# A change to a kernel

A Trainium2 kernel in raw Bass. Each change is traced through the code before it is run; then its result is given, and at the end why.

## The inputs

From the reference program:

~~~python
kernel_name = 'mk_seq_preln_d1_jaxref_r4_b99a35'
_drawn_inputs = setup_inputs
def setup_inputs(seed: int=0):
    np.random.seed(seed)
    _w = jnp.asarray
    def _L0_attn_setup():
        import jax, jax.numpy as jnp
        import numpy as np
        DIM, H, KV, HD, WIN = (256, 16, 4, 64, 128)
        EPS = 1e-06
        def rmsnorm(x, w, eps=EPS):
            return x * jax.lax.rsqrt(jnp.mean(x * x, axis=-1, keepdims=True) + eps) * w
        key = jax.random.key(seed)
        ks = jax.random.split(key, 7)
        B, T = (4, 512)
        s = 0.02
        return {'x': jax.random.normal(ks[0], (B, T, DIM), dtype=jnp.float32), 'wq': jax.random.normal(ks[1], (H * HD, DIM), dtype=jnp.float32) * s, 'wk': jax.random.normal(ks[2], (KV * HD, DIM), dtype=jnp.float32) * s, 'wv': jax.random.normal(ks[3], (KV * HD, DIM), dtype=jnp.float32) * s, 'wo': jax.random.normal(ks[4], (DIM, H * HD), dtype=jnp.float32) * s, 'q_norm_w': jnp.ones((HD,), dtype=jnp.float32), 'k_norm_w': jnp.ones((HD,), dtype=jnp.float32)}
    _L0_attn_in = _L0_attn_setup()
    def _L0_ffn_setup():
        import jax, jax.numpy as jnp
        import numpy as np
        key = jax.random.key(seed)
        ks = jax.random.split(key, 5)
        B, S, D_in, D_out, E, R = (4, 256, 256, 256, 8, 16)
        x = jax.random.normal(ks[0], (B, S, D_in), dtype=jnp.float32)
        weight = jax.random.normal(ks[1], (D_out, D_in), dtype=jnp.float32) / np.sqrt(D_in)
        gate_w = jax.random.normal(ks[2], (E, D_in), dtype=jnp.float32) / np.sqrt(D_in)
        lora_U = jax.random.normal(ks[3], (E, R, D_in), dtype=jnp.float32) / np.sqrt(D_in)
        lora_V = jax.random.normal(ks[4], (E, D_out, R), dtype=jnp.float32) / np.sqrt(R)
        return {'x': x, 'weight': weight, 'gate_w': gate_w, 'lora_U': lora_U, 'lora_V': lora_V}
    _L0_ffn_in = _L0_ffn_setup()
    _d = {'L0_attn_x': _L0_attn_in['x'], 'L0_attn_wq': _L0_attn_in['wq'], 'L0_attn_wk': _L0_attn_in['wk'], 'L0_attn_wv': _L0_attn_in['wv'], 'L0_attn_wo': _L0_attn_in['wo'], 'L0_attn_q_norm_w': _L0_attn_in['q_norm_w'], 'L0_attn_k_norm_w': _L0_attn_in['k_norm_w'], 'L0_ffn_weight': _L0_ffn_in['weight'], 'L0_ffn_gate_w': _L0_ffn_in['gate_w'], 'L0_ffn_lora_U': _L0_ffn_in['lora_U'], 'L0_ffn_lora_V': _L0_ffn_in['lora_V']}
    _x0 = _d['L0_attn_x']
    _d['L0_attn_x'] = jax.random.normal(jax.random.fold_in(jax.random.key(seed), 1), (32, 512, 256), dtype=_x0.dtype)
    del _x0
    return _d
def setup_inputs(seed=0):
    import zlib
    import numpy as np
    out = dict(_drawn_inputs(seed))
    spreads = {'L0_attn_q_norm_w': (1.0, 0.6), 'L0_attn_k_norm_w': (1.0, 0.6)}
    factors = {'L0_ffn_gate_w': 3.823}
    for name, (base, spread) in spreads.items():
        noise = np.random.default_rng([zlib.crc32(name.encode()), seed]).standard_normal(out[name].shape)
        drawn = base * np.exp(spread * noise) if base else spread * noise
        out[name] = jnp.asarray(drawn.astype(out[name].dtype))
    for name, factor in factors.items():
        out[name] = (out[name] * factor).astype(out[name].dtype)
    return out
~~~

## The kernel

This version passes the check below. Parts that the changes do not touch are left out, as marked.

~~~python
import concourse.bass as bass
from concourse import mybir
from contextlib import ExitStack
F32 = mybir.dt.float32
F32R = mybir.dt.float32r
I32 = mybir.dt.int32
ALU = mybir.AluOpType
ACT = mybir.ActivationFunctionType
AX = mybir.AxisListType
P = 128
SEQS, SEQ_LEN, DIM = 32, 512, 256
HEADS, KV_HEADS, HD = 16, 4, 64
REP = HEADS // KV_HEADS
QDIM, KVDIM = HEADS * HD, KV_HEADS * HD
EXPERTS, RANK = 8, 16
ER = EXPERTS * RANK
FFN_OUT = DIM + ER + EXPERTS
KC = DIM // P
YC = QDIM // P
TPS = SEQ_LEN // P
TILES = SEQS * TPS
BANK = 512
LN_EPS, RMS_EPS = 1e-5, 1e-6
MASKED = -1e30
O_EARLY = 4
NORM_BY_ACT = (2,)
CONSTANTS = 7
class Tile:
    def __init__(self, j, k):
        self.j, self.k = j, k
    def __add__(self, d):
        return Tile(self.j, self.k + d)
    def __sub__(self, d):
        return Tile(self.j, self.k - d)
    @property
    def live(self):
        return not isinstance(self.j, int) or 0 <= TPS * self.j + self.k < TILES
    @property
    def slot(self):
        return self.k % TPS
    @property
    def par(self):
        return self.k % 2
    def count(self, per=1, more=0):
        return self.j * (TPS * per) + (self.k * per + more)
    def turn(self, ring):
        return self.j * (TPS // ring) + (self.k // ring + 1)
class Group:
    def __init__(self, tile, g):
        self.tile, self.g = tile + g // KV_HEADS, g % KV_HEADS
    @property
    def live(self):
        return self.tile.live
    @property
    def par(self):
        return self.g % 2
    def done(self, before=0):
        return self.tile.count(KV_HEADS, self.g + 1 - before)
    def prev_done(self):
        n, k = KV_HEADS * (TPS - 1), self.tile.k
        return self.tile.j * n + (k // TPS * n + (KV_HEADS * (k % TPS - 1) + self.g + 1 if k % TPS else 0))
def wait(eng, sem, value):
    if not isinstance(value, int) or value > 0:
        eng.wait_ge(sem, value)
def steps(eng, step):
    for T in range(-3, TPS):
        step(Tile(0, T))
    with eng.Fori(1, SEQS - 1) as j:
        for k in range(TPS):
            step(Tile(j, k))
    for T in range(TILES - TPS, TILES + 2):
        step(Tile(0, T))
def layer(nc, x, w_qkv, w_o, w_ffn, w_v, norm_w, out):
    ctx = ExitStack()
    with ctx:
        def sb(name, shape, dt=F32):
            return ctx.enter_context(nc.sbuf_tensor(name, shape, dt))
        def sem(name):
            return ctx.enter_context(nc.semaphore(name))
# ... lines 80 to 97 left out
        q_ms, q_ve, q_r = sb("q_ms", [P, HEADS]), sb("q_ve", [P, HEADS]), sb("q_r", [P, HEADS])
        k_nn = sb("k_nn", [P, KV_HEADS, 2, HD])
        q_n = sb("q_n", [P, HEADS, HD])
        q_hl = sb("q_hl", [P, HEADS, 2, HD], F32R)
        qT = sb("qT", [P, 2, HEADS, P], F32R)
        kT_h, kT_l = (sb(n, [P, KV_HEADS, (TPS + 1) * P], F32R) for n in ("kT_h", "kT_l"))
        vz_h, vz_l = (sb(n, [P, TPS, KV_HEADS, 3 * HD], F32R) for n in ("vz_h", "vz_l"))
        merged = sb("merged", [P, 2, REP, P])
        neg_max, den, rden = sb("neg_max", [P, 2, REP]), sb("den", [P, 2, REP]), sb("rden", [P, 2, REP])
        probs = sb("probs", [P, 2, REP, P])
        pT = sb("pT", [P, 2, 2, REP, P], F32R)
        pT_own, pT_prev = (sb(n, [P, 2, 2, REP, P], F32R) for n in ("pT_own", "pT_prev"))
        yT_h, yT_l = (sb(n, [P, 2, YC, P], F32R) for n in ("yT_h", "yT_l"))
        x1, hn = sb("x1", [P, DIM]), sb("hn", [P, DIM])
        h_stats, h_mv, h_ve, h_rstd = sb("h_stats", [P, 6]), sb("h_mv", [P, 2]), sb("h_ve", [P, 1]), sb("h_rstd", [P, 1])
        hT_h, hT_l = sb("hT_h", [P, KC, P], F32R), sb("hT_l", [P, KC, P], F32R)
        g_negmax, g_exp, g_den, g_rden, gate = sb("g_negmax", [P, 1]), sb("g_exp", [P, EXPERTS]), sb("g_den", [P, 1]), sb("g_rden", [P, 1]), sb("gate", [P, EXPERTS])
        tg = sb("tg", [P, EXPERTS, RANK])
        tgT_h, tgT_l = sb("tgT_h", [P, P], F32R), sb("tgT_l", [P, P], F32R)
        ob = sb("ob", [P, 2, DIM])
        ps_scores = ctx.enter_context(nc.psum_tensor("ps_scores", [P, REP, 2 * P], F32))
        ps_pT = ctx.enter_context(nc.psum_tensor("ps_pT", [P, REP, P], F32))
        ps_y = ctx.enter_context(nc.psum_tensor("ps_y", [P, BANK], F32))
        ps_post = ctx.enter_context(nc.psum_tensor("ps_post", [P, BANK], F32))
        ps_a, ps_b, ps_c = (ctx.enter_context(nc.psum_tensor(f"ps_{n}", [P, BANK], F32)) for n in "abc")
        s_w, s_nwl = [sem(f"weight{n}_loaded") for n in range(6)], sem("norm_weights_loaded")
        s_wh, s_wl, s_const, s_ident_r, s_zero, s_nw = (sem(n) for n in ("weights_high", "weights_low", "constants_set", "ident_r_set", "zeros_set", "norm_product_set"))
        s_x = [sem(f"x_loaded{n}") for n in range(TPS)]
        s_xst, s_xmv, s_xve, s_xrstd, s_xc, s_xn, s_xt, s_xth, s_xtl = (sem(n) for n in ("x_stats_done", "x_mean_done", "x_var_done", "x_rstd_done", "x_centred", "x_normed", "x_transposed", "xT_high", "xT_low"))
        s_kv, s_q = sem("kv_projected"), [sem(f"q{n}_projected") for n in range(2)]
        s_ksq, s_kms, s_kve, s_kr, s_kn = (sem(n) for n in ("k_squared", "k_summed", "k_mean_square", "k_rms_done", "k_normed"))
        s_vh, s_vl = sem("v_high"), sem("v_low")
        s_qsq, s_qms, s_qve, s_qr, s_qn, s_qh, s_ql = ([sem(f"q{n}_{what}") for n in range(2)] for what in ("squared", "summed", "mean_square", "rms_done", "normed", "high", "low"))
        s_kt, s_kth, s_ktl = sem("k_transposed"), sem("kT_high"), sem("kT_low")
        s_qt, s_qT = sem("q_transposed"), sem("qT_stored")
        s_s, s_own, s_merged, s_max, s_exp, s_rden, s_pn = (sem(n) for n in ("scores_done", "own_scores_copied", "scores_merged", "max_done", "exp_done", "rden_done", "probs_normed"))
        s_pt, s_ph, s_pl, s_po, s_pp, s_pv, s_yh, s_yl = (sem(n) for n in ("probs_transposed", "pT_high", "pT_low", "pT_own_done", "pT_prev_done", "pv_done", "yT_high", "yT_low"))
        s_o, s_x1, s_hst, s_hmv, s_hve, s_hrstd, s_hn, s_ht, s_hth, s_htl = (sem(n) for n in ("o_projected", "x1_done", "h_stats_done", "h_mean_done", "h_var_done", "h_rstd_done", "h_normed", "h_transposed", "hT_high", "hT_low"))
        s_ffn, s_gmax, s_gexp, s_grd, s_gate, s_tg, s_tt, s_tth, s_ttl, s_lv = (sem(n) for n in ("ffn_projected", "gate_max_done", "gate_exp_done", "gate_rden_done", "gate_done", "t_gated", "t_transposed", "tgT_high", "tgT_low", "lora_added"))
        s_ob = sem("out_ready")
        s_st = [sem(f"out_stored{n}") for n in range(2)]
        block = ctx.enter_context(nc.Block())
        WEIGHTS = []
# ... lines 141 to 143 left out
        QKV = 3
        def plain(n):
            _w, high, _low, at = WEIGHTS[n]
            _, c, cols = high.shape
            return w_plain[:, at:at + c * cols].rearrange("p (c n) -> p c n", c=c)
        @block.sync
        def _(sp):
            def load_x(tile):
                sp.dma_start(xs[:, tile.slot, :], x[bass.ds(tile.count(P), P), :]).then_inc(s_x[tile.slot], 16)
            def load_weight(n):
                sp.dma_start(plain(n), WEIGHTS[n][0].rearrange("(c p) n -> p c n", p=P)).then_inc(s_w[n], 16)
# ... lines 155 to 164 left out
            def step(T):
                if (T + 3).live and T.k >= 0:
                    wait(sp, s_x1, T.count())
                    load_x(T + 3)
                if (T - 2).live:
                    sp.wait_ge(s_ob, (T - 1).count())
                    sp.dma_start(out[bass.ds((T - 2).count(P), P), :], ob[:, (T - 2).par, :]).then_inc(s_st[(T - 2).par], 16)
# ... lines 172 to 175 left out
        def _(pool):
            pool.memset(ident[:], 0.0).then_inc(s_const, 1)
            pool.memset(later_key[:], 0.0).then_inc(s_const, 1)
            pool.memset(neg_later[:], 0.0).then_inc(s_const, 1)
            pool.memset(minus_half[:], -0.5).then_inc(s_const, 1)
            pool.wait_ge(s_const, 4)
            pool.affine_select(out=ident[:], in_=ident[:], compare_op=ALU.not_equal, fill=1.0, base=0,
                               pattern=[[-1, P]], channel_multiplier=1).then_inc(s_const, 1)
            for m, fill in ((later_key, 1.0), (neg_later, MASKED)):
                pool.affine_select(out=m[:], in_=m[:], compare_op=ALU.is_ge, fill=fill, base=0,
                                   pattern=[[-1, P]], channel_multiplier=1).then_inc(s_const, 1)
            def set_zeros():
                for m in (kT_h, kT_l):
                    pool.memset(m[:, :, 0:P].bitcast(F32), 0.0)
                for m in (vz_h, vz_l):
                    for c in (0, 2 * HD):
                        last = pool.memset(m[:, :, :, c:c + HD].rearrange("p s g d -> p (s g) d").bitcast(F32), 0.0)
                last.then_inc(s_zero, 1)
            def split_probs(G):
                if not G.live:
                    return
                b = G.par
                src = pT[:, b].bitcast(F32).rearrange("p a h q -> p (a h) q")
                wait(pool, s_pl, G.done())
                wait(pool, s_pv, G.done(2))
                pool.tensor_tensor(pool_spare[:, G.g:G.g + 1], minus_half[:, 0:1], minus_half[:, 0:1], ALU.mult)
                pool.affine_select(out=pT_own[:, b].rearrange("p a h q -> p (a h) q"), in_=src, compare_op=ALU.is_ge,
                                   fill=0.0, base=0, pattern=[[0, 2 * REP], [1, P]], channel_multiplier=-1).then_inc(s_po, 1)
                if G.tile.slot:
                    pool.affine_select(out=pT_prev[:, b].rearrange("p a h q -> p (a h) q"), in_=src, compare_op=ALU.is_gt,
                                       fill=0.0, base=0, pattern=[[0, 2 * REP], [-1, P]], channel_multiplier=1).then_inc(s_pp, 1)
            def power(tile, ready, out_, in_, done):
                if tile.live:
                    pool.wait_ge(ready, (tile + 1).count())
                    n = in_.shape[-1]
                    pool.tensor_tensor(out_, in_, minus_half[:, 0:n], ALU.pow).then_inc(done, 1)
            def low_q(tile, n):
                if tile.live:
                    c = slice(8 * n, 8 * n + 8)
                    pool.wait_ge(s_qh[n], (tile + 1).count())
                    pool.tensor_tensor(q_hl[:, c, 1], q_n[:, c], q_hl[:, c, 0].bitcast(F32), ALU.subtract).then_inc(s_ql[n], 1)
            def step(T):
                split_probs(Group(T, 0))
                if T.k == -2:
                    set_zeros()
                power(T + 1, s_kve, k_r[:], k_ve[:], s_kr)
                low_q(T + 1, 0)
                split_probs(Group(T, 1))
                power(T + 1, s_qve[1], q_r[:, 8:16], q_ve[:, 8:16], s_qr[1])
                power(T - 1, s_hve, h_rstd[:], h_ve[:], s_hrstd)
                split_probs(Group(T, 2))
                low_q(T + 1, 1)
                split_probs(Group(T, 3))
                power(T + 3, s_xve, x_rstd[:], x_ve[:], s_xrstd)
                if (T + 3).live:
                    wait(pool, s_xt, (T + 3).count())
                    pool.tensor_tensor(xc[:], xs[:, (T + 3).slot], x_mv[:, 0:1].to_broadcast([P, DIM]), ALU.subtract).then_inc(s_xc, 1)
                power(T + 2, s_qve[0], q_r[:, 0:8], q_ve[:, 0:8], s_qr[0])
                if (T + 3).live:
                    pool.wait_ge(s_xrstd, (T + 4).count())
                    pool.wait_ge(s_xc, (T + 4).count())
                    pool.tensor_tensor(xn[:], xc[:], x_rstd[:, 0:1].to_broadcast([P, DIM]), ALU.mult).then_inc(s_xn, 1)
            steps(pool, step)
        @block.scalar
        def _(act):
            def high_weights(first, end):
                for n in range(first, end):
                    act.wait_ge(s_w[n], 16)
                    nc.scalar.activation(WEIGHTS[n][1], plain(n), ACT.Copy).then_inc(s_wh, 1)
            high_weights(0, 1)
            def high_probs(G):
                if G.live:
                    act.wait_ge(s_pt, G.done())
                    wait(act, s_po, G.done(2))
                    wait(act, s_pp, Group(G.tile, G.g - 2).prev_done())
                    nc.scalar.activation(pT[:, G.par, 0], ps_pT[:], ACT.Copy).then_inc(s_ph, 1)
            def exps(G, half):
                if G.live:
                    if not half:
                        act.wait_ge(s_max, G.done())
                        wait(act, s_pt, G.done(2))
                    for h in range(2 * half, 2 * half + 2):
                        last = nc.scalar.activation(probs[:, G.par, h], merged[:, G.par, h], ACT.Exp,
                                                    bias=neg_max[:, G.par, h:h + 1], accum_out=den[:, G.par, h:h + 1])
                    last.then_inc(s_exp, 1)
            def normalise(G):
                if G.live and G.g in NORM_BY_ACT:
                    act.wait_ge(s_rden, G.done())
                    for h in range(REP):
                        last = nc.scalar.activation(probs[:, G.par, h], probs[:, G.par, h], ACT.Copy, scale=rden[:, G.par, h:h + 1])
                    last.then_inc(s_pn, 1)
            def own_scores(G):
                if G.live and G.tile.slot:
                    act.wait_ge(s_s, G.done())
                    wait(act, s_exp, 2 * G.done(2))
                    nc.scalar.activation(merged[:, G.par], ps_scores[:, :, P:2 * P], ACT.Copy).then_inc(s_own, 1)
            def high_y(G):
                if G.live:
                    act.wait_ge(s_pv, G.done())
                    nc.scalar.activation(yT_h[:, G.tile.par, 2 * G.g:2 * G.g + 2], ps_y[:, 0:2 * P].rearrange("p (c q) -> p c q", c=2), ACT.Copy).then_inc(s_yh, 1)
            def square_q(tile, n, ps):
                if tile.live:
                    act.wait_ge(s_q[n], (tile + 1).count())
                    nc.scalar.activation(q_sq[n][:], ps[:], ACT.Square).then_inc(s_qsq[n], 1)
            def store_qT(tile, n, ps):
                if tile.live:
                    act.wait_ge(s_qt, tile.count(4, n + 1))
                    nc.scalar.activation(qT[:, tile.par, 4 * n:4 * n + 4], ps[:].rearrange("p (h q) -> p h q", h=4), ACT.Copy).then_inc(s_qT, 1)
            def high_T(tile, ready, out_, ps, done):
                if tile.live:
                    act.wait_ge(ready, (tile + 1).count())
                    nc.scalar.activation(out_, ps[:, 0:out_.shape[-1]], ACT.Copy).then_inc(done, 1)
            def high_q(tile, n):
                if tile.live:
                    act.wait_ge(s_qn[n], (tile + 1).count())
                    wait(act, s_qt, tile.count(4, 2 * n + 2 - 4))
                    nc.scalar.activation(q_hl[:, 8 * n:8 * n + 8, 0], q_n[:, 8 * n:8 * n + 8], ACT.Copy).then_inc(s_qh[n], 1)
            def step(T):
                if T.k == -2:
                    high_weights(1, QKV)
                high_probs(Group(T, 0))
                exps(Group(T, 1), 0)
                if T.k == -1:
                    high_weights(QKV, len(WEIGHTS))
                exps(Group(T, 1), 1)
                high_T(T - 2, s_tt, tgT_h[:], ps_y[:, 2 * P:3 * P], s_tth)
                if (T + 1).live:
                    act.wait_ge(s_kv, (T + 2).count())
                    nc.scalar.activation(k_sq[:], ps_b[:, 0:KVDIM], ACT.Square).then_inc(s_ksq, 1)
                high_y(Group(T - 1, 3))
                if (T + 1).live:
                    if T.k == -1:
                        act.wait_ge(s_zero, 1)
                    nc.scalar.activation(vz_h[:, (T + 1).slot, :, HD:2 * HD], ps_b[:, KVDIM:].rearrange("p (g d) -> p g d", g=KV_HEADS),
                                         ACT.Copy).then_inc(s_vh, 1)
                own_scores(Group(T, 2))
                normalise(Group(T, 1))
                square_q(T + 1, 1, ps_c)
                high_q(T + 1, 0)
                high_probs(Group(T, 1))
                exps(Group(T, 2), 0)
                exps(Group(T, 2), 1)
                high_y(Group(T, 0))
                high_T(T + 2, s_xt, xT_h[:].rearrange("p c q -> p (c q)"), ps_y[:, 2 * P:4 * P], s_xth)
                own_scores(Group(T, 3))
                normalise(Group(T, 2))
                if (T + 1).live:
                    act.wait_ge(s_kt, (T + 2).count())
                    if T.k == -1:
                        act.wait_ge(s_nw, 1)
                    c = ((T + 1).slot + 1) * P
                    nc.scalar.activation(kT_h[:, :, c:c + P], ps_a[:].rearrange("p (g k) -> p g k", g=KV_HEADS), ACT.Copy,
                                         scale=qk_w[:, 0:1]).then_inc(s_kth, 1)
                store_qT(T + 1, 0, ps_b)
                high_probs(Group(T, 2))
                exps(Group(T, 3), 0)
                exps(Group(T, 3), 1)
                own_scores(Group(T + 1, 0))
                high_y(Group(T, 1))
                store_qT(T + 1, 1, ps_b)
                high_q(T + 1, 1)
                normalise(Group(T, 3))
                normalise(Group(T + 1, 0))
                high_T(T - 1, s_ht, hT_h[:].rearrange("p c q -> p (c q)"), ps_b, s_hth)
                square_q(T + 2, 0, ps_a)
                exps(Group(T + 1, 0), 0)
                high_probs(Group(T, 3))
                high_y(Group(T, 2))
                exps(Group(T + 1, 0), 1)
                own_scores(Group(T + 1, 1))
                store_qT(T + 1, 2, ps_b)
                store_qT(T + 1, 3, ps_c)
                if (T - 1).live:
                    act.wait_ge(s_gmax, T.count())
                    nc.scalar.activation(g_exp[:], ps_post[:, DIM + ER:FFN_OUT], ACT.Exp, bias=g_negmax[:, 0:1],
                                         accum_out=g_den[:, 0:1]).then_inc(s_gexp, 1)
            steps(act, step)
        @block.vector
        def _(dve):
            dve.wait_ge(s_const, CONSTANTS)
            nc.vector.tensor_copy(ident_r[:], ident[:]).then_inc(s_ident_r, 1)
            def low_weights(first, end):
                for n in range(first, end):
                    dve.wait_ge(s_wh, n + 1)
                    nc.vector.tensor_tensor(WEIGHTS[n][2], plain(n), WEIGHTS[n][1].bitcast(F32), ALU.subtract).then_inc(s_wl, 1)
            def mean_and_var(tile, st, mv, ve, s_st_, s_mv_, s_ve_):
                if tile.live:
                    n = (tile + 1).count()
                    if isinstance(n, int):
                        dve.wait_ge(s_st_, n)
                    nc.vector.bn_aggr(mv[:], st[:]).then_inc(s_mv_, 1)
                    dve.wait_ge(s_mv_, n)
                    nc.vector.tensor_scalar_add(ve[:], mv[:, 1:2], LN_EPS).then_inc(s_ve_, 1)
            def low_probs(G):
                if G.live:
                    dve.wait_ge(s_ph, G.done())
                    nc.vector.tensor_tensor(pT[:, G.par, 1], ps_pT[:], pT[:, G.par, 0].bitcast(F32), ALU.subtract).then_inc(s_pl, 1)
            def wait_own(G):
                if G.live and G.tile.slot:
                    dve.wait_ge(s_own, G.prev_done())
            def merge(G):
                if G.live:
                    m = merged[:, G.par]
                    every = [P, REP, P]
                    if G.tile.slot:
                        nc.vector.copy_predicated(m, later_key[:].bitcast(I32).unsqueeze(1).to_broadcast(every),
                                                  ps_scores[:, :, 0:P]).then_inc(s_merged, 1)
                    else:
                        dve.wait_ge(s_s, G.done())
                        wait(dve, s_exp, 2 * G.done(2))
                        nc.vector.tensor_tensor(m, ps_scores[:, :, P:2 * P], neg_later[:].unsqueeze(1).to_broadcast(every),
                                                ALU.add).then_inc(s_merged, 1)
            def maximum(G):
                if G.live:
                    dve.wait_ge(s_merged, G.done())
                    nc.vector.tensor_reduce(neg_max[:, G.par], merged[:, G.par], AX.X, ALU.max, negate=True).then_inc(s_max, 1)
            def inverse(G):
                if G.live:
                    dve.wait_ge(s_exp, G.done() * 2)
                    nc.vector.reciprocal(rden[:, G.par], den[:, G.par]).then_inc(s_rden, 1)
            def norm_probs(G):
                if G.live and G.g not in NORM_BY_ACT:
                    dve.wait_ge(s_rden, G.done())
                    nc.vector.tensor_tensor(probs[:, G.par], probs[:, G.par], rden[:, G.par].unsqueeze(2).to_broadcast([P, REP, P]),
                                            ALU.mult).then_inc(s_pn, 1)
            def low_y(G):
                if G.live:
                    dve.wait_ge(s_yh, G.done())
                    c = slice(2 * G.g, 2 * G.g + 2)
                    nc.vector.tensor_tensor(yT_l[:, G.tile.par, c], ps_y[:, 0:2 * P].rearrange("p (c q) -> p c q", c=2), yT_h[:, G.tile.par, c].bitcast(F32),
                                            ALU.subtract).then_inc(s_yl, 1)
            def sum_squares(tile, sq, ms, ready, done):
                if tile.live:
                    dve.wait_ge(ready, (tile + 1).count())
                    nc.vector.reduce_sum(ms, sq.rearrange("p (h d) -> p h d", d=HD), AX.X).then_inc(done, 1)
            def mean_square(tile, ms, ve, ready, done):
                if tile.live:
                    dve.wait_ge(ready, (tile + 1).count())
                    nc.vector.tensor_scalar(ve, ms, 1.0 / HD, RMS_EPS, ALU.mult, ALU.add).then_inc(done, 1)
            def norm_q(tile, n, ps):
                if tile.live:
                    c = slice(8 * n, 8 * n + 8)
                    dve.wait_ge(s_qr[n], (tile + 1).count())
                    nc.vector.tensor_tensor(q_n[:, c], ps[:].rearrange("p (h d) -> p h d", d=HD),
                                            q_r[:, c].unsqueeze(2).to_broadcast([P, 8, HD]), ALU.mult).then_inc(s_qn[n], 1)
            def low_T(tile, ready, out_, ps, hi, done):
                if tile.live:
                    n = out_.shape[-1]
                    dve.wait_ge(ready, (tile + 1).count())
                    nc.vector.tensor_tensor(out_, ps[:, 0:n], hi.bitcast(F32), ALU.subtract).then_inc(done, 1)
            def flat(a):
                return a[:].rearrange("p c q -> p (c q)")
            def step(T):
                if T.k == -2:
                    low_weights(0, QKV)
                low_probs(Group(T, 0))
                inverse(Group(T, 1))
                norm_probs(Group(T, 1))
                low_y(Group(T - 1, 3))
                if T.k == -1:
                    low_weights(QKV, len(WEIGHTS))
                    dve.wait_ge(s_nwl, 16)
                    nc.vector.tensor_scalar(qk_w[:], nw[:, 0:1], nw[:, 1:2], float(HD) ** -0.5, ALU.mult, ALU.mult).then_inc(s_nw, 1)
                low_T(T - 2, s_tth, tgT_l[:], ps_y[:, 2 * P:3 * P], tgT_h[:], s_ttl)
                norm_q(T + 1, 0, ps_a)
                if (T - 2).live:
                    dve.wait_ge(s_lv, (T - 1).count())
                    wait(dve, s_st[(T - 2).par], (T - 2).turn(2) * 16 - 16)
                    nc.vector.tensor_tensor(ob[:, (T - 2).par], ps_post[:, 0:DIM], x1[:], ALU.add).then_inc(s_ob, 1)
                wait_own(Group(T, 2))
                sum_squares(T + 1, k_sq[:], k_ms[:], s_ksq, s_kms)
                merge(Group(T, 2))
                maximum(Group(T, 2))
                mean_square(T + 1, k_ms[:], k_ve[:], s_kms, s_kve)
                low_probs(Group(T, 1))
                if (T + 1).live:
                    dve.wait_ge(s_vh, (T + 2).count())
                    s = (T + 1).slot
                    nc.vector.tensor_tensor(vz_l[:, s, :, HD:2 * HD], ps_b[:, KVDIM:].rearrange("p (g d) -> p g d", g=KV_HEADS),
                                            vz_h[:, s, :, HD:2 * HD].bitcast(F32), ALU.subtract).then_inc(s_vl, 1)
                if (T + 1).live:
                    dve.wait_ge(s_kr, (T + 2).count())
                    wait(dve, s_kt, (T + 1).count())
                    every = [P, KV_HEADS, 2, HD]
                    nc.vector.tensor_tensor(k_nn[:], ps_b[:, 0:KVDIM].rearrange("p (g d) -> p g d", g=KV_HEADS).unsqueeze(2).to_broadcast(every),
                                            k_r[:].unsqueeze(2).unsqueeze(3).to_broadcast(every), ALU.mult).then_inc(s_kn, 1)
                inverse(Group(T, 2))
                low_T(T + 2, s_xth, flat(xT_l), ps_y[:, 2 * P:4 * P], flat(xT_h), s_xtl)
                low_y(Group(T, 0))
# ... lines 465 to 470 left out
                if (T + 1).live:
                    dve.wait_ge(s_kth, (T + 2).count())
                    c = ((T + 1).slot + 1) * P
                    nc.vector.scalar_tensor_tensor(kT_l[:, :, c:c + P], ps_a[:].rearrange("p (g k) -> p g k", g=KV_HEADS), qk_w[:, 0:1],
                                                   kT_h[:, :, c:c + P].bitcast(F32), op0=ALU.mult, op1=ALU.subtract).then_inc(s_ktl, 1)
                if (T - 1).live:
                    dve.wait_ge(s_o, T.count())
                    nc.vector.tensor_tensor(x1[:], ps_post[:, 0:DIM], xs[:, (T - 1).slot], ALU.add).then_inc(s_x1, 1)
                if (T - 1).live:
                    dve.wait_ge(s_x1, T.count())
                    nc.vector.bn_stats(h_stats[:], x1[:]).then_inc(s_hst, 1)
                low_probs(Group(T, 2))
                if (T - 1).live:
                    dve.wait_ge(s_hst, T.count())
                inverse(Group(T, 3))
                mean_and_var(T - 1, h_stats, h_mv, h_ve, s_hst, s_hmv, s_hve)
                norm_probs(Group(T, 3))
                low_y(Group(T, 1))
                wait_own(Group(T + 1, 0))
                norm_q(T + 1, 1, ps_c)
                if (T - 1).live:
                    dve.wait_ge(s_hrstd, T.count())
                    nc.vector.tensor_scalar(hn[:], x1[:], h_mv[:, 0:1], h_rstd[:, 0:1], ALU.subtract, ALU.mult).then_inc(s_hn, 1)
                merge(Group(T + 1, 0))
                maximum(Group(T + 1, 0))
                if (T + 3).live:
                    dve.wait_ge(s_x[(T + 3).slot], (T + 3).turn(TPS) * 16)
                    nc.vector.bn_stats(x_stats[:], xs[:, (T + 3).slot]).then_inc(s_xst, 1)
                low_T(T - 1, s_hth, flat(hT_l), ps_b, flat(hT_h), s_htl)
                low_probs(Group(T, 3))
                inverse(Group(T + 1, 0))
                low_y(Group(T, 2))
                norm_probs(Group(T + 1, 0))
                if (T + 3).live:
                    dve.wait_ge(s_xst, (T + 4).count())
                wait_own(Group(T + 1, 1))
                if (T - 1).live:
                    dve.wait_ge(s_ffn, T.count())
                    nc.vector.tensor_reduce(g_negmax[:], ps_post[:, DIM + ER:FFN_OUT], AX.X, ALU.max, negate=True).then_inc(s_gmax, 1)
                sum_squares(T + 2, q_sq[0][:], q_ms[:, 0:8], s_qsq[0], s_qms[0])
                merge(Group(T + 1, 1))
                if (T - 1).live:
                    dve.wait_ge(s_gexp, T.count())
                    nc.vector.reciprocal(g_rden[:], g_den[:]).then_inc(s_grd, 1)
                maximum(Group(T + 1, 1))
                if (T - 1).live:
                    dve.wait_ge(s_grd, T.count())
                    nc.vector.tensor_scalar(gate[:], g_exp[:], g_rden[:, 0:1], 1.0 / RANK, ALU.mult, ALU.mult).then_inc(s_gate, 1)
                mean_and_var(T + 3, x_stats, x_mv, x_ve, s_xst, s_xmv, s_xve)
                if (T - 1).live:
# ... lines 521 to 526 left out
        def _(pe):
            def three(ps, stat_h, stat_l, mov_h, mov_l, first, last, onto_ended=False):
                nc.tensor.matmul(ps, stat_h, mov_h, start=first, stop=False, skip_group_check=onto_ended)
                nc.tensor.matmul(ps, stat_l, mov_h, start=False, stop=False, skip_group_check=onto_ended)
                return nc.tensor.matmul(ps, stat_h, mov_l, start=False, stop=last, skip_group_check=onto_ended)
            def transpose_probs(G):
                if G.live:
                    pe.wait_ge(s_pn, G.done())
                    wait(pe, s_pl, G.done(1))
                    for h in range(REP):
                        last = nc.tensor.transpose(ps_pT[:, h], probs[:, G.par, h], ident[:])
                    last.then_inc(s_pt, 1)
            def scores(G):
                if not G.live:
                    return
                T, g = G.tile, G.g
                pe.wait_ge(s_qT, T.count(4, g + 1))
                if g == 0:
                    pe.wait_ge(s_ktl, (T + 1).count())
                wait(pe, s_merged, G.done(1))
                keys = slice(T.slot * P, (T.slot + 2) * P)
                for h in range(REP):
                    q = qT[:, T.par, REP * g + h]
                    nc.tensor.matmul(ps_scores[:, h], q, kT_h[:, g, keys], start=True, stop=False)
                    last = nc.tensor.matmul(ps_scores[:, h], q, kT_l[:, g, keys], start=False, stop=True)
                last.then_inc(s_s, 1)
            def attend(G):
                if not G.live:
                    return
                T, g = G.tile, G.g
                wait(pe, s_yl, G.done(1))
                blocks = [(T.slot, pT_own)] + ([(T.slot - 1, pT_prev)] if T.slot else [])
                pe.wait_ge(s_po, G.done())
                if g == 0:
                    pe.wait_ge(s_vl, (T + 1).count())
                n = 0
                for s, pt in blocks:
                    if n:
                        pe.wait_ge(s_pp, G.prev_done())
                    for half in range(2):
                        cols = slice(HD - HD * half, HD - HD * half + P)
                        vh, vl = vz_h[:, s, g, cols], vz_l[:, s, g, cols]
                        ph, pl = (pt[:, G.par, m, 2 * half:2 * half + 2] for m in range(2))
                        for v, p in ((vh, ph), (vl, ph), (vh, pl)):
                            last = nc.tensor.matmul(ps_y[:, 0:2 * P], v, p, start=n == 0, stop=n == 6 * len(blocks) - 1)
                            n += 1
                last.then_inc(s_pv, 1)
            def project(ps, cols, done):
                for c in range(KC):
                    last = three(ps[:, 0:cols.stop - cols.start], xT_h[:, c], xT_l[:, c], wqkv_h[:, c, cols], wqkv_l[:, c, cols], c == 0, c == KC - 1)
                last.then_inc(done, 1)
            def transpose_q(n, ps):
                for h in range(4):
                    last = nc.tensor.transpose(ps[:, h * P:(h + 1) * P].bitcast(F32R), q_hl[:, 4 * n + h].rearrange("p a d -> p (a d)"), ident_r[:])
                last.then_inc(s_qt, 1)
            pe.wait_ge(s_const, CONSTANTS)
            pe.wait_ge(s_ident_r, 1)
            def project_out(tile, chunks):
                for c in chunks:
                    last = three(ps_post[:, 0:DIM], yT_h[:, tile.par, c], yT_l[:, tile.par, c], wo_h[:, c], wo_l[:, c], c == 0, c == YC - 1)
                if c == YC - 1:
                    last.then_inc(s_o, 1)
            def transpose_block(ps, src, n):
                for c in range(n):
                    last = nc.tensor.transpose(ps[:, c * P:(c + 1) * P], src[:, c * P:(c + 1) * P], ident[:])
                return last
            def step(T):
# ... lines 594 to 617 left out
                if (T - 1).live:
                    pe.wait_ge(s_yl, T.count(4, -1))
                    wait(pe, s_ob, (T - 1).count())
                    project_out(T - 1, range(0, O_EARLY))
                attend(Group(T, 0))
                scores(Group(T, 3))
                if (T + 1).live:
                    pe.wait_ge(s_kn, (T + 2).count())
                    for g in range(KV_HEADS):
                        last = nc.tensor.transpose(ps_a[:, g * P:(g + 1) * P], k_nn[:, g].rearrange("p a d -> p (a d)"), ident[:])
                    last.then_inc(s_kt, 1)
                if (T - 1).live:
                    pe.wait_ge(s_yl, T.count(4))
                    project_out(T - 1, range(O_EARLY, YC))
                if (T + 1).live:
                    pe.wait_ge(s_vl, (T + 2).count())
                    pe.wait_ge(s_ql[0], (T + 2).count())
                    transpose_q(0, ps_b)
                transpose_probs(Group(T, 2))
                attend(Group(T, 1))
                scores(Group(T + 1, 0))
                if (T + 1).live:
                    transpose_q(1, ps_b)
                if (T + 2).live:
                    wait(pe, s_ktl, (T + 2).count())
                    pe.wait_ge(s_xtl, (T + 3).count())
                    project(ps_a, slice(0, BANK), s_q[0])
                transpose_probs(Group(T, 3))
                if (T - 1).live:
                    pe.wait_ge(s_hn, T.count())
                    wait(pe, s_qT, min_count(T + 1, 4, 2))
                    transpose_block(ps_b, hn, KC).then_inc(s_ht, 1)
                attend(Group(T, 2))
                scores(Group(T + 1, 1))
# ... lines 652 to 667 left out
def min_count(tile, per=1, more=0):
    n = tile.count(per, more)
    return min(n, TILES * per) if isinstance(n, int) else n
def kernel(L0_attn_x, L0_attn_wq, L0_attn_wk, L0_attn_wv, L0_attn_wo, L0_attn_q_norm_w, L0_attn_k_norm_w,
# ... lines 672 to 688 left out
    args = [nc.dram_tensor(n, a.shape, F32, kind="ExternalInput").ap() for n, a in arrays.items()]
    out = nc.dram_tensor("out", [SEQS * SEQ_LEN, DIM], F32, kind="ExternalOutput").ap()
# ... lines 691 to 694 left out
~~~

## The check

Each version is built for the chip and then run in the instruction-level simulator with its race detector on. The run must end, and the outputs must be finite and agree with the reference within bounds. A version can fail by a data race, a semaphore race, a deadlock, NaN or inf, wrong values, a read of memory that it has not written, or a refusal by the build. The simulator fills memory that was never written with NaN and refuses most reads of bytes that still belong to an earlier tile. The race detector takes semaphore waits and drains, with what follows from them, as order. Queue order serves between TensorE's matmuls and transposes, except in the row-tile case below; on another engine it does not order a compute instruction's write after an earlier compute instruction's read, whatever the distance. It also counts as data races, when nothing orders them, two engines on one PSUM bank and 32-partition quadrant, reads included; two matmuls from different row tiles of one tiling mode into one bank and quadrant; and two Pool instructions in which different Q7 cores both read or both write the same 16 partitions, the cores being counted from each operand's start partition. A wait on an engine's compute instruction covers its earlier compute instructions. Most reads of SBUF or PSUM bytes last written under another tensor's name are refused, padding included.

## Change 1, to the kernel above

~~~diff
--- before.py
+++ after.py
@@ -101,12 +101,11 @@
         q_hl = sb("q_hl", [P, HEADS, 2, HD], F32R)
         qT = sb("qT", [P, 2, HEADS, P], F32R)
         kT_h, kT_l = (sb(n, [P, KV_HEADS, (TPS + 1) * P], F32R) for n in ("kT_h", "kT_l"))
-        vz_h, vz_l = (sb(n, [P, TPS, KV_HEADS, 3 * HD], F32R) for n in ("vz_h", "vz_l"))
+        v = sb("v", [P, TPS, KV_HEADS, HD])
         merged = sb("merged", [P, 2, REP, P])
         neg_max, den, rden = sb("neg_max", [P, 2, REP]), sb("den", [P, 2, REP]), sb("rden", [P, 2, REP])
         probs = sb("probs", [P, 2, REP, P])
-        pT = sb("pT", [P, 2, 2, REP, P], F32R)
-        pT_own, pT_prev = (sb(n, [P, 2, 2, REP, P], F32R) for n in ("pT_own", "pT_prev"))
+        pT, pT_own, pT_prev = (sb(n, [P, 2, REP, P]) for n in ("pT", "pT_own", "pT_prev"))
         yT_h, yT_l = (sb(n, [P, 2, YC, P], F32R) for n in ("yT_h", "yT_l"))
         x1, hn = sb("x1", [P, DIM]), sb("hn", [P, DIM])
         h_stats, h_mv, h_ve, h_rstd = sb("h_stats", [P, 6]), sb("h_mv", [P, 2]), sb("h_ve", [P, 1]), sb("h_rstd", [P, 1])
@@ -126,12 +125,12 @@
         s_xst, s_xmv, s_xve, s_xrstd, s_xc, s_xn, s_xt, s_xth, s_xtl = (sem(n) for n in ("x_stats_done", "x_mean_done", "x_var_done", "x_rstd_done", "x_centred", "x_normed", "x_transposed", "xT_high", "xT_low"))
         s_kv, s_q = sem("kv_projected"), [sem(f"q{n}_projected") for n in range(2)]
         s_ksq, s_kms, s_kve, s_kr, s_kn = (sem(n) for n in ("k_squared", "k_summed", "k_mean_square", "k_rms_done", "k_normed"))
-        s_vh, s_vl = sem("v_high"), sem("v_low")
+        s_v = sem("v_stored")
         s_qsq, s_qms, s_qve, s_qr, s_qn, s_qh, s_ql = ([sem(f"q{n}_{what}") for n in range(2)] for what in ("squared", "summed", "mean_square", "rms_done", "normed", "high", "low"))
         s_kt, s_kth, s_ktl = sem("k_transposed"), sem("kT_high"), sem("kT_low")
         s_qt, s_qT = sem("q_transposed"), sem("qT_stored")
         s_s, s_own, s_merged, s_max, s_exp, s_rden, s_pn = (sem(n) for n in ("scores_done", "own_scores_copied", "scores_merged", "max_done", "exp_done", "rden_done", "probs_normed"))
-        s_pt, s_ph, s_pl, s_po, s_pp, s_pv, s_yh, s_yl = (sem(n) for n in ("probs_transposed", "pT_high", "pT_low", "pT_own_done", "pT_prev_done", "pv_done", "yT_high", "yT_low"))
+        s_pt, s_pT, s_po, s_pp, s_pv, s_yh, s_yl = (sem(n) for n in ("probs_transposed", "pT_stored", "pT_own_done", "pT_prev_done", "pv_done", "yT_high", "yT_low"))
         s_o, s_x1, s_hst, s_hmv, s_hve, s_hrstd, s_hn, s_ht, s_hth, s_htl = (sem(n) for n in ("o_projected", "x1_done", "h_stats_done", "h_mean_done", "h_var_done", "h_rstd_done", "h_normed", "h_transposed", "hT_high", "hT_low"))
         s_ffn, s_gmax, s_gexp, s_grd, s_gate, s_tg, s_tt, s_tth, s_ttl, s_lv = (sem(n) for n in ("ffn_projected", "gate_max_done", "gate_exp_done", "gate_rden_done", "gate_done", "t_gated", "t_transposed", "tgT_high", "tgT_low", "lora_added"))
         s_ob = sem("out_ready")
@@ -186,24 +185,20 @@
                                    pattern=[[-1, P]], channel_multiplier=1).then_inc(s_const, 1)
             def set_zeros():
                 for m in (kT_h, kT_l):
-                    pool.memset(m[:, :, 0:P].bitcast(F32), 0.0)
-                for m in (vz_h, vz_l):
-                    for c in (0, 2 * HD):
-                        last = pool.memset(m[:, :, :, c:c + HD].rearrange("p s g d -> p (s g) d").bitcast(F32), 0.0)
+                    last = pool.memset(m[:, :, 0:P].bitcast(F32), 0.0)
                 last.then_inc(s_zero, 1)
             def split_probs(G):
                 if not G.live:
                     return
                 b = G.par
-                src = pT[:, b].bitcast(F32).rearrange("p a h q -> p (a h) q")
-                wait(pool, s_pl, G.done())
+                wait(pool, s_pT, G.done())
                 wait(pool, s_pv, G.done(2))
                 pool.tensor_tensor(pool_spare[:, G.g:G.g + 1], minus_half[:, 0:1], minus_half[:, 0:1], ALU.mult)
-                pool.affine_select(out=pT_own[:, b].rearrange("p a h q -> p (a h) q"), in_=src, compare_op=ALU.is_ge,
-                                   fill=0.0, base=0, pattern=[[0, 2 * REP], [1, P]], channel_multiplier=-1).then_inc(s_po, 1)
+                pool.affine_select(out=pT_own[:, b], in_=pT[:, b], compare_op=ALU.is_ge,
+                                   fill=0.0, base=0, pattern=[[0, REP], [1, P]], channel_multiplier=-1).then_inc(s_po, 1)
                 if G.tile.slot:
-                    pool.affine_select(out=pT_prev[:, b].rearrange("p a h q -> p (a h) q"), in_=src, compare_op=ALU.is_gt,
-                                       fill=0.0, base=0, pattern=[[0, 2 * REP], [-1, P]], channel_multiplier=1).then_inc(s_pp, 1)
+                    pool.affine_select(out=pT_prev[:, b], in_=pT[:, b], compare_op=ALU.is_gt,
+                                       fill=0.0, base=0, pattern=[[0, REP], [-1, P]], channel_multiplier=1).then_inc(s_pp, 1)
             def power(tile, ready, out_, in_, done):
                 if tile.live:
                     pool.wait_ge(ready, (tile + 1).count())
@@ -243,12 +238,12 @@
                     act.wait_ge(s_w[n], 16)
                     nc.scalar.activation(WEIGHTS[n][1], plain(n), ACT.Copy).then_inc(s_wh, 1)
             high_weights(0, 1)
-            def high_probs(G):
+            def store_pT(G):
                 if G.live:
                     act.wait_ge(s_pt, G.done())
                     wait(act, s_po, G.done(2))
                     wait(act, s_pp, Group(G.tile, G.g - 2).prev_done())
-                    nc.scalar.activation(pT[:, G.par, 0], ps_pT[:], ACT.Copy).then_inc(s_ph, 1)
+                    nc.scalar.activation(pT[:, G.par], ps_pT[:], ACT.Copy).then_inc(s_pT, 1)
             def exps(G, half):
                 if G.live:
                     if not half:
@@ -293,7 +288,7 @@
             def step(T):
                 if T.k == -2:
                     high_weights(1, QKV)
-                high_probs(Group(T, 0))
+                store_pT(Group(T, 0))
                 exps(Group(T, 1), 0)
                 if T.k == -1:
                     high_weights(QKV, len(WEIGHTS))
@@ -304,15 +299,13 @@
                     nc.scalar.activation(k_sq[:], ps_b[:, 0:KVDIM], ACT.Square).then_inc(s_ksq, 1)
                 high_y(Group(T - 1, 3))
                 if (T + 1).live:
-                    if T.k == -1:
-                        act.wait_ge(s_zero, 1)
-                    nc.scalar.activation(vz_h[:, (T + 1).slot, :, HD:2 * HD], ps_b[:, KVDIM:].rearrange("p (g d) -> p g d", g=KV_HEADS),
-                                         ACT.Copy).then_inc(s_vh, 1)
+                    nc.scalar.activation(v[:, (T + 1).slot], ps_b[:, KVDIM:].rearrange("p (g d) -> p g d", g=KV_HEADS),
+                                         ACT.Copy).then_inc(s_v, 1)
                 own_scores(Group(T, 2))
                 normalise(Group(T, 1))
                 square_q(T + 1, 1, ps_c)
                 high_q(T + 1, 0)
-                high_probs(Group(T, 1))
+                store_pT(Group(T, 1))
                 exps(Group(T, 2), 0)
                 exps(Group(T, 2), 1)
                 high_y(Group(T, 0))
@@ -327,7 +320,7 @@
                     nc.scalar.activation(kT_h[:, :, c:c + P], ps_a[:].rearrange("p (g k) -> p g k", g=KV_HEADS), ACT.Copy,
                                          scale=qk_w[:, 0:1]).then_inc(s_kth, 1)
                 store_qT(T + 1, 0, ps_b)
-                high_probs(Group(T, 2))
+                store_pT(Group(T, 2))
                 exps(Group(T, 3), 0)
                 exps(Group(T, 3), 1)
                 own_scores(Group(T + 1, 0))
@@ -339,7 +332,7 @@
                 high_T(T - 1, s_ht, hT_h[:].rearrange("p c q -> p (c q)"), ps_b, s_hth)
                 square_q(T + 2, 0, ps_a)
                 exps(Group(T + 1, 0), 0)
-                high_probs(Group(T, 3))
+                store_pT(Group(T, 3))
                 high_y(Group(T, 2))
                 exps(Group(T + 1, 0), 1)
                 own_scores(Group(T + 1, 1))
@@ -366,10 +359,6 @@
                     nc.vector.bn_aggr(mv[:], st[:]).then_inc(s_mv_, 1)
                     dve.wait_ge(s_mv_, n)
                     nc.vector.tensor_scalar_add(ve[:], mv[:, 1:2], LN_EPS).then_inc(s_ve_, 1)
-            def low_probs(G):
-                if G.live:
-                    dve.wait_ge(s_ph, G.done())
-                    nc.vector.tensor_tensor(pT[:, G.par, 1], ps_pT[:], pT[:, G.par, 0].bitcast(F32), ALU.subtract).then_inc(s_pl, 1)
             def wait_own(G):
                 if G.live and G.tile.slot:
                     dve.wait_ge(s_own, G.prev_done())
@@ -428,7 +417,6 @@
             def step(T):
                 if T.k == -2:
                     low_weights(0, QKV)
-                low_probs(Group(T, 0))
                 inverse(Group(T, 1))
                 norm_probs(Group(T, 1))
                 low_y(Group(T - 1, 3))
@@ -447,14 +435,9 @@
                 merge(Group(T, 2))
                 maximum(Group(T, 2))
                 mean_square(T + 1, k_ms[:], k_ve[:], s_kms, s_kve)
-                low_probs(Group(T, 1))
-                if (T + 1).live:
-                    dve.wait_ge(s_vh, (T + 2).count())
-                    s = (T + 1).slot
-                    nc.vector.tensor_tensor(vz_l[:, s, :, HD:2 * HD], ps_b[:, KVDIM:].rearrange("p (g d) -> p g d", g=KV_HEADS),
-                                            vz_h[:, s, :, HD:2 * HD].bitcast(F32), ALU.subtract).then_inc(s_vl, 1)
                 if (T + 1).live:
                     dve.wait_ge(s_kr, (T + 2).count())
+                    dve.wait_ge(s_v, (T + 2).count())
                     wait(dve, s_kt, (T + 1).count())
                     every = [P, KV_HEADS, 2, HD]
                     nc.vector.tensor_tensor(k_nn[:], ps_b[:, 0:KVDIM].rearrange("p (g d) -> p g d", g=KV_HEADS).unsqueeze(2).to_broadcast(every),
@@ -479,7 +462,6 @@
                 if (T - 1).live:
                     dve.wait_ge(s_x1, T.count())
                     nc.vector.bn_stats(h_stats[:], x1[:]).then_inc(s_hst, 1)
-                low_probs(Group(T, 2))
                 if (T - 1).live:
                     dve.wait_ge(s_hst, T.count())
                 inverse(Group(T, 3))
@@ -497,7 +479,6 @@
                     dve.wait_ge(s_x[(T + 3).slot], (T + 3).turn(TPS) * 16)
                     nc.vector.bn_stats(x_stats[:], xs[:, (T + 3).slot]).then_inc(s_xst, 1)
                 low_T(T - 1, s_hth, flat(hT_l), ps_b, flat(hT_h), s_htl)
-                low_probs(Group(T, 3))
                 inverse(Group(T + 1, 0))
                 low_y(Group(T, 2))
                 norm_probs(Group(T + 1, 0))
@@ -532,7 +513,7 @@
             def transpose_probs(G):
                 if G.live:
                     pe.wait_ge(s_pn, G.done())
-                    wait(pe, s_pl, G.done(1))
+                    wait(pe, s_pT, G.done(1))
                     for h in range(REP):
                         last = nc.tensor.transpose(ps_pT[:, h], probs[:, G.par, h], ident[:])
                     last.then_inc(s_pt, 1)
@@ -558,18 +539,15 @@
                 blocks = [(T.slot, pT_own)] + ([(T.slot - 1, pT_prev)] if T.slot else [])
                 pe.wait_ge(s_po, G.done())
                 if g == 0:
-                    pe.wait_ge(s_vl, (T + 1).count())
+                    pe.wait_ge(s_v, (T + 1).count())
                 n = 0
                 for s, pt in blocks:
                     if n:
                         pe.wait_ge(s_pp, G.prev_done())
                     for half in range(2):
-                        cols = slice(HD - HD * half, HD - HD * half + P)
-                        vh, vl = vz_h[:, s, g, cols], vz_l[:, s, g, cols]
-                        ph, pl = (pt[:, G.par, m, 2 * half:2 * half + 2] for m in range(2))
-                        for v, p in ((vh, ph), (vl, ph), (vh, pl)):
-                            last = nc.tensor.matmul(ps_y[:, 0:2 * P], v, p, start=n == 0, stop=n == 6 * len(blocks) - 1)
-                            n += 1
+                        last = nc.tensor.matmul(ps_y[HD * half:HD * half + HD, 0:2 * P], v[:, s, g], pt[:, G.par, 2 * half:2 * half + 2],
+                                                start=n == 0, stop=n == len(blocks) - 1)
+                    n += 1
                 last.then_inc(s_pv, 1)
             def project(ps, cols, done):
                 for c in range(KC):
@@ -630,7 +608,7 @@
                     pe.wait_ge(s_yl, T.count(4))
                     project_out(T - 1, range(O_EARLY, YC))
                 if (T + 1).live:
-                    pe.wait_ge(s_vl, (T + 2).count())
+                    pe.wait_ge(s_v, (T + 2).count())
                     pe.wait_ge(s_ql[0], (T + 2).count())
                     transpose_q(0, ps_b)
                 transpose_probs(Group(T, 2))
~~~

### Trace

1. Hunks in order.
- `vz_h/vz_l` become one F32 `v` [P,4,4,64]; `pT`, `pT_own`, `pT_prev` become F32 [P,2,4,128]. SBUF shrinks.
- `s_vh/s_vl` become `s_v`; `s_ph/s_pl` become `s_pT`.
- Pool: `set_zeros` clears only `kT`; `split_probs` waits on `s_pT` and selects over [4,128].
- ACT: `high_probs` becomes `store_pT`; the `v` copy loses `act.wait_ge(s_zero, 1)`.
- DVE: `low_probs` and the `vz_l` subtract are removed; the `k_nn` multiply gains `wait_ge(s_v, ...)`.
- PE: `transpose_probs` waits on `s_pT`; `attend` issues fp32 matmuls into partition halves of `ps_y`; `transpose_q(0, ps_b)` waits on `s_v`.

2. The removed `s_zero` wait. What else does it order? `set_zeros` still writes `kT_h/kT_l[:, :, 0:P]`, on Pool at step k=-2, and increments `s_zero`. `scores` for a slot-0 tile reads `keys = slice(0, 2P)`, so the matmuls for tile 0 read columns 0:128 of `kT_h` and `kT_l`, written only by these memsets. Before the change the chain was: memset, `s_zero`, ACT wait in step -1, the later ACT `kT_h` copy, `s_kth`, DVE `kT_l`, `s_ktl`, the PE wait in `scores` for g == 0. After the change no printed line waits on `s_zero`. PE lines are partly left out and are not relied on.

3. Does another chain replace it? The first reader is `scores(Group(T + 1, 0))` in PE step -1, after `pe.wait_ge(s_ktl, 1)` and `pe.wait_ge(s_qT, 1)`. Pool's queue after `set_zeros`, in step -2: `power(T + 1, ...)` is tile -1, dead; `power(T + 3, s_xve...)` increments `s_xrstd`; `xc` increments `s_xc`; `power(T + 2, s_qve[0], ...)` for tile 0 increments `s_qr[0]` to 1; `xn` increments `s_xn`. In step -1 Pool runs `power(T + 1, s_kve, k_r...)` for tile 0, which increments `s_kr` to 1. DVE in step -1 waits `dve.wait_ge(s_kr, (T + 2).count())` = 1 before `k_nn`, and later writes `kT_l` with `s_ktl` = 1, for which PE waits. The check states that a wait on an engine's compute instruction covers its earlier compute instructions, so the `s_kr` wait covers both memsets. The chain memset, `s_kr`, DVE, `s_ktl`, PE holds without `s_zero`. `v` has no zero padding now, so the ACT copy needs no memset.

4. `v` written before read. ACT writes `v[:, (T+1).slot]` in step T and increments `s_v` once per tile; tile t leaves t+1. `attend` for g == 0 waits `s_v >= (T + 1).count()` = t+1: tile 0 needs 1, tile 5 needs 6, tile 127 needs 128. The previous block, slot-1, was written one tile earlier under the same name. Overwrite: slot of tile T+1 was last read by `attend` of tile T-2 (as previous block) or T-3. Just before the copy, `high_y(Group(T - 1, 3))` waits `s_pv` for all of tile T-1, which covers those matmuls. For T = -1 there is no earlier reader. For T = 0 slot 1 is fresh.

5. Bank `ps_b`. ACT reads it for `k_sq`, then for `v`; DVE reads it for `k_nn`. The Trainium skill, PSUM page, says that two engines reading one bank and quadrant collide. The new `dve.wait_ge(s_v, (T + 2).count())` puts `k_nn` after both ACT reads. PE's `transpose_q(0, ps_b)` formerly waited `s_vl`, the last DVE read together with `k_nn`. Now: `pe.wait_ge(s_kn, ...)` earlier in the same step covers DVE, and `s_v` covers ACT. The remaining ACT use, `store_qT(T + 1, 0, ps_b)`, waits on `s_qt`.

6. `ps_pT` and `pT`. ACT is now the only reader of `ps_pT`. `transpose_probs(G)` waits `s_pT >= G.done(1)`: group number 1 has no wait, number 2 needs 1, number 512 needs 511. `store_pT` is called for groups 0..3 in each step, one increment each, matching `done()`. Its overwrite of `pT[:, par]` waits `s_po` at `done(2)` and `s_pp` at the `prev_done` of g-2, unchanged; for g = 0, tile 1, `Group(tile, -2)` is tile 0 group 2, `prev_done` 0, and slot-0 tiles have no `pT_prev` select. Pool's overwrite of `pT_own/prev` waits `s_pv` at `done(2)`. All 128 partitions start at 0, so each Q7 core keeps its own partitions.

7. Waits lost with `low_probs`: DVE's `wait_ge(s_ph, G.done())`, which told DVE of ACT's progress. Several of the following DVE instructions are tested.
- `inverse(G)` writes `rden[:, par]`; waits `s_exp` at 2·done. The earlier reader is `normalise` or `norm_probs` of G-2. `exps(G)` waits `s_pt` at `done(2)`, whose transposes waited `s_pn` of G-2. Ordered.
- `maximum(G)` writes `neg_max[:, par]`, read by `exps(G-2)`; `merge` follows `s_own` (ACT, after those exps) or `s_exp` at 2·done(2).
- `low_y` waits `s_yh`; `low_T` waits its own ACT semaphore; `norm_q(T+1, 0, ps_a)` follows `s_qr`, which descends from `square_q`. `q_n` overwrite against `high_q` and `low_q` of the previous tile: `s_qr[n]` is a Pool increment after `low_q` of the previous tile, which waited `s_qh`.
- Bank `ps_y`: `low_y(Group(T,0))` and `low_T(T + 2, s_xth, ... ps_y[:, 2P:4P])`: ACT runs `high_y(G0)` then `high_T`; DVE waits `s_xth` first, covering both. In the first part, ACT runs `high_T(T-2)` then `high_y(T-1,3)`; DVE waits `s_yh` first. `low_y(T,1)`, `low_y(T,2)` meet no other ACT read of `ps_y` until PE's next `attend`, which waits `s_yl`.
- The gate chain on `ps_post` carries its own semaphores.
The other direction: PE's and Pool's `s_pl` waits told them of DVE's progress. `transpose_probs` still waits `s_pn`; for g = 2 that is ACT's increment, after `s_rden`. `scores` waits `s_merged`, `attend` waits `s_yl`. One `s_pn` concern: ACT and DVE both increment it. `norm_probs(T,1)` against `normalise(T,2)`: the latter waits `s_rden` of group 2, a later DVE instruction. `norm_probs(T,3)` follows `inverse(T,3)`, which waits `s_exp` from ACT after `normalise(T,2)`. The increments stay ordered.

8. The new `attend`. With two blocks: n = 0, half 0 writes partitions 0:64 with start, half 1 writes 64:128 with start; n = 1 accumulates each with stop. The Trainium skill, PSUM page, says `first_mm` clears bits only in the quadrants written, so the second start leaves quadrants 0-1 alone; it also clears bits, not data, of columns 256:512. Shapes: stationary [128, 64], moving [128, 2, 128] = 256 columns, output [64, 256]. Both operands are fp32 in SBUF at partition 0: one row tile, two column tiles, (0,0) and (0,64), which may share a bank. Values: formerly half 0 used `cols` 64:192, placing v in output rows 0:64 for heads 0-1, and half 1 used 0:128, placing v in rows 64:128 for heads 2-3. The new halves match. `s_pv` sits on the last matmul, and matmuls complete in order. With one block, start and stop are both set on each half.

9. Other PE writers of `ps_y` (x and tg transposes into 256:512) are in left-out lines. They are full-array instructions on the same queue, all starting at row 0.

10. Weighing. No fault is certain. The dropped `s_zero` wait is replaced by `dve.wait_ge(s_kr, ...)` leading to `s_ktl`. The riskiest new access is the half-partition matmul pair in `ps_y`, kept correct by `start=n == 0` per quadrant pair and ordered by `wait(pe, s_yl, G.done(1))`. Remaining risk lies in left-out PE and DVE lines that leaned on `s_pl`. A pass is forecast.

Verdict before the run: it passes the check (chance of passing: 71 in 100).

### Result

The version passed the check. It also gave the right result on a Trainium2 chip.

## Why change 1 passed

A near version failed with a data race:

~~~text
PsumBankConflict: PSUM bank conflict (core 0): DVE READ(ps_b) and the earlier Activation READ(ps_b) both use PSUM bank 6, partitions 0-31, and nothing orders them: the earlier instruction is Activation instruction #10 and engine DVE is only synchronized with Activation instructions through #9.
Prior Instruction I-721 : ACT Activation out=[dt.float32@v_set:[[1024, 128], [1, 256]]] in=[dt.float32@ps_b_set+256:[[512, 128], [1, 256]], 0, 1, 0] func=ActivationFunctionType.Copy  update:S[v_stored]++1
[cut]
~~~

From that version to this one:

~~~diff
--- before.py
+++ after.py
@@ -438,4 +438,5 @@
                 if (T + 1).live:
                     dve.wait_ge(s_kr, (T + 2).count())
+                    dve.wait_ge(s_v, (T + 2).count())
                     wait(dve, s_kt, (T + 1).count())
                     every = [P, KV_HEADS, 2, HD]
~~~

The exposed place is bank `ps_b`. In ACT's step the `k_sq` Square and then the `v` copy read it, and DVE's `k_nn` multiply reads it too. The rule comes from the check and the message, and the Trainium skill, PSUM page, agrees: two engines on one bank and quadrant collide, reads included, even on disjoint columns.

In the old kernel `dve.wait_ge(s_vh, (T + 2).count())`, ahead of the `vz_l` subtract, put every later DVE read of `ps_b` after ACT's copy. The change deletes that block. The other waits fall short: `s_kr` descends from `s_ksq` through `s_kms` and `s_kve`, and `low_y` waits `s_yh`, both on ACT instructions issued before the copy. `wait_own(Group(T, 2))` waits on a later ACT instruction, but only when `T` is live and its slot is not 0.

The near version shows the gap. I-721 reads `ps_b_set+256` and increments `v_stored`; it is Activation instruction #10, and DVE was synchronized only through #9, likely the `k_sq` Square of tile 0. The DVE read is not printed, but the code fixes it as `k_nn`: it is the only DVE read of `ps_b` in that step before `low_T(T + 2, s_xth, ...)` waits on an ACT instruction later than the copy. The added `dve.wait_ge(s_v, (T + 2).count())` asks for 1 at that step, which is I-721's own increment.

The split matmuls hold because `start=n == 0` clears bits only in the quadrants that each half writes.

The trace in hindsight. Step 5 decided it: it named the read-against-read collision on `ps_b` and the `s_v` wait that closes it. Step 10 ranked the `ps_y` halves as riskiest; the near run puts the real exposure on `ps_b`. Step 5's "The remaining ACT use, `store_qT(T + 1, 0, ps_b)`" is false: ACT also reads `ps_b` in `store_qT` 1 and 2 and in `high_T(T - 1, s_ht, ...)`. Step 7's "until PE's next `attend`" and step 9 rested on left-out PE lines. The pass settles those doubts under the race detector's rules, along with the dropped `s_zero` and `s_pl` waits; the chip run confirms the values of step 8.

To carry over. When a change deletes a low-part instruction together with its wait, list the later instructions on that engine that touch the same PSUM bank and check that a wait still puts them after the other engine's read. Test the first step and the slot-0 steps, where conditional waits such as `wait_own` are skipped.
